# A change to a kernel

A Trainium2 kernel in Tile for eight cores. Each change is traced through the code before it is run; then its result is given, and at the end why.

## The inputs

From the reference program:

~~~python
kernel_name = 'mk_decoder_preln_d1_seqx_r4_195fe3'
~~~

The reference program's inputs, by name, type and shape, before any split over the cores:

~~~text
x: bfloat16 [16, 128, 1024]
ctx_4096: bfloat16 [16, 128, 1024]
L0_attn_Wq: bfloat16 [1024, 1024]
L0_attn_Wk: bfloat16 [1024, 256]
L0_attn_Wv: bfloat16 [1024, 256]
L0_attn_Wo: bfloat16 [1024, 1024]
L0_ffn_W_res: bfloat16 [16, 1024]
L0_ffn_W_pre: bfloat16 [4, 1024]
L0_ffn_W_post: bfloat16 [4, 1024]
L0_ffn_H_res_base: bfloat16 [4, 4]
L0_ffn_H_pre_base: bfloat16 [4]
L0_ffn_H_post_base: bfloat16 [4]
L0_ffn_gate: bfloat16 [1]
L0_ffn_W_branch: bfloat16 [256, 256]
~~~

## The kernel

This version passes the check below.

~~~python
import numpy as np
import ml_dtypes
from concourse import mybir
from concourse import replica_groups as rg
F32 = mybir.dt.float32
BF = mybir.dt.bfloat16
ALU = mybir.AluOpType
AF = mybir.ActivationFunctionType
X = mybir.AxisListType.X
NEG = -1.0e9
CORES = [list(range(8))]
SPLIT = 49
THR = 46
EV = {'vO1', 'WT11', 'vFo11', 'qn00', 'kT0', 'nT11', 'po10', 'r2q10', 'xT00', 'qT10', 'W11', 'x100', 'kT1', 'x101', 'qf00', 'qn10', 'pe11', 'r2q01', 'xT11', 'cT11', 'nT00', 'WT00', 'vFo01', 'kn0', 'A10', 'qT00', 'W00', 'po01'}
PR = dict(kv0=28.5, q00=28.5, att00=29, q01=28.5, att01=29, ctx0=29.5, wo0=28.5, kv1=29.5, q10=29, att10=29.5, q11=29.5, att11=28.5, ctx1=30.5, wo1=27, xat00=28, xat01=29.5, ffa0=30, xat10=29.5, xat11=29, ffa1=30, wc=30.5, nat00=27.5, xbt00=29, nat01=28, xbt01=29, nat10=29.5, xbt10=29.5, nat11=28.5, xbt11=30)
def input_shard_spec():
    s = (("core_a", "core_b", "hbm"), None, None)
    return {"x": s, "ctx_4096": s}
def _consts():
    n = 128
    t = np.arange(n)
    I = np.eye(n)
    def fwd(freqs, even):
        m = np.zeros((n, n))
        ang = 2 * np.pi * np.outer(t, freqs) / n
        m[:, :64] = np.cos(ang)
        m[:, 64:] = -np.sin(ang)
        if even:
            m[:, 64] = (-1.0) ** t
        return m
    fe = np.arange(64)
    fo = np.arange(64) + 0.5
    Fe, Fo = fwd(fe, True), fwd(fo, False)
    def inv(freqs, even, conj_first, scale):
        g1 = np.zeros((n, n))
        g2 = np.zeros((n, n))
        ang = 2 * np.pi * np.outer(freqs, t) / n
        c, s = np.cos(ang) * 2 / n, np.sin(ang) * 2 / n
        g1[:64], g1[64:] = c, c
        sgn = 1.0 if conj_first else -1.0
        g2[:64], g2[64:] = sgn * s, -sgn * s
        if even:
            g1[0] = 1.0 / n
            g1[64] = (-1.0) ** t / n
            g2[0] = 0
            g2[64] = 0
        return g1 * scale, g2 * scale
    G1, G2 = inv(fe, True, True, 1.0)
    Ge1, Ge2 = inv(fe, True, False, 0.5)
    Go1, Go2 = inv(fo, False, False, 0.5)
    D = I.copy()
    D[127, :] -= 1.0
    sel = np.zeros((n, n))
    sel[127, :] = 1.0
    invf = 1.0 / (500000.0 ** (np.arange(0, 32, 2) / 32.0))
    ang = np.outer(t, invf)
    cos = np.concatenate([np.cos(ang)] * 2, axis=1)
    sin = np.concatenate([-np.sin(ang), np.sin(ang)], axis=1)
    mN = np.where(t[None, :] > t[:, None], NEG, 0.0)
    def rep4(m):
        c = np.zeros((n, 4, n))
        for rho in range(4):
            for a in range(4):
                c[32 * rho : 32 * rho + 32, a] = m[32 * a : 32 * a + 32]
        return c.reshape(n, 4 * n)
    first = dict(ident=I, cos=cos, sin=sin)
    masks = dict(mC=rep4(mN), mCT=rep4(mN.T))
    second = dict(DFe=D @ Fe, DFo=D @ Fo, Fe=Fe, Fo=Fo, G1=G1, G2=G2, Ge1=Ge1, Ge2=Ge2, Go1=Go1, Go2=Go2, sel=sel)
    return first, masks, second
def kernel(tc, ins, outs):
    nc = tc.nc
    V, S, T, G = nc.vector, nc.scalar, nc.tensor, nc.gpsimd
    out = outs[0]
    first, masks, second = _consts()
    pools = []
    def bfarr(d):
        return np.concatenate([d[k] for k in d], axis=1).astype(ml_dtypes.bfloat16)
    import contextlib
    with contextlib.ExitStack() as es:
        cp = es.enter_context(tc.sbuf_pool(name="cp", bufs=1))
        wk = es.enter_context(tc.sbuf_pool(name="wk", bufs=2))
        w8 = es.enter_context(tc.sbuf_pool(name="w8", bufs=8))
        w4 = es.enter_context(tc.sbuf_pool(name="w4", bufs=4))
        big = es.enter_context(tc.sbuf_pool(name="big", bufs=1))
        wqp = es.enter_context(tc.sbuf_pool(name="wqp", bufs=2))
        psB = es.enter_context(tc.psum_pool(name="psB", bufs=1))
        NB = 8
        slots = [0.0] * NB
        sid = {}
        now = [0.0]
        def pb(dt=F32):
            w = 512 if dt == F32 else 1024
            k = min((s, i) for i, s in enumerate(slots) if s is not None)[1]
            t = psB.tile([128, w], dt, name="pb", tag="pb%d" % k)
            sid[id(t)] = (k, t)
            slots[k] = None
            return t
        def rel(t):
            slots[sid.pop(id(t))[0]] = now[0]
        def mm(o, l, r, start, stop, **kw):
            T.matmul(o, l, r, start=start, stop=stop, skip_group_check=True, **kw)
        def ecopy(key, o, i, n, lat):
            on_v = key in EV
            yield ("V" if on_v else "S"), ((62 + n) / 0.96 - 1 if on_v else 52 + n * 0.836), lat
            (V.tensor_copy if on_v else S.copy)(o, i)
        def etm(key, o, i0, i1, n, lat):
            on_g = key in EV
            yield ("G" if on_g else "V"), (100 + 2 * n if on_g else (66 + n / 2) / 0.96), lat
            (G if on_g else V).tensor_tensor(o, i0, i1, op=ALU.mult)
        S.preload_act_table_set("natural_log_exp_and_others")
        eps = cp.tile([128, 2], F32, name="eps")
        V.memset(eps[:, 0:1], 1e-5)
        V.memset(eps[:, 1:2], 1e-5 * 1.1920929e-07)
        wz = cp.tile([128, 512], BF, name="wz")
        V.memset(wz[:], 1.0)
        x = cp.tile([128, 2, 1024], BF, name="x")
        for b in range(2):
            nc.sync.dma_start(x[:, b], ins["x"][b])
        cst1 = cp.tile([128, sum(v.shape[1] for v in first.values())], BF, name="cst1")
        c1 = nc.inline_tensor(bfarr(first), name="cst_first")
        G.dma_start(cst1[:], c1[:, :])
        base = cp.tile([128, 25], BF, name="base")
        G.dma_start(base[:, 0:16], ins["L0_ffn_H_res_base"][:, :].flatten().partition_broadcast(128))
        G.dma_start(base[:, 16:20], ins["L0_ffn_H_pre_base"][:].partition_broadcast(128))
        G.dma_start(base[:, 20:24], ins["L0_ffn_H_post_base"][:].partition_broadcast(128))
        G.dma_start(base[:, 24:25], ins["L0_ffn_gate"][:].partition_broadcast(128))
        cst2 = cp.tile([128, sum(v.shape[1] for v in second.values())], BF, name="cst2")
        c2 = nc.inline_tensor(bfarr(second), name="cst_second")
        cstm = cp.tile([128, 1024], BF, name="cstm")
        cm_ = nc.inline_tensor(bfarr(masks), name="cst_masks")
        C = {}
        for tl, dd in ((cst1, first), (cstm, masks), (cst2, second)):
            o = 0
            for k, v in dd.items():
                C[k] = tl[:, o : o + v.shape[1]]
                o += v.shape[1]
        ident = C["ident"]
        wkv = cp.tile([128, 8, 512], BF, name="wkv")
        for a in range(2):
            for i, k in enumerate(("k", "v")):
                wv = ins["L0_attn_W" + k][:, :].rearrange("(a p) n -> p a n", p=128)
                nc.sync.dma_start(wkv[:, 4 * a : 4 * a + 4, 256 * i : 256 * i + 256], wv[:, 4 * a : 4 * a + 4])
        wqv = ins["L0_attn_Wq"][:, :].rearrange("(a p) n -> p a n", p=128)
        wqs = [wqp.tile([128, 8, 512], BF, name="wq") for h in range(2)]
        for h in range(2):
            for a in range(2):
                nc.sync.dma_start(wqs[h][:, 4 * a : 4 * a + 4], wqv[:, 4 * a : 4 * a + 4, 512 * h : 512 * h + 512])
            if h == 0:
                nc.sync.dma_start(cstm[:], cm_[:, :])
        nc.sync.dma_start(cst2[:], c2[:, :])
        ctx = cp.tile([128, 2, 1024], BF, name="ctx")
        for b in range(2):
            nc.sync.dma_start(ctx[:, b], ins["ctx_4096"][b])
        wo = big.tile([128, 8, 1024], BF, name="wo", offset=0)
        wov = ins["L0_attn_Wo"][:, :].rearrange("(a p) n -> p a n", p=128)
        for a in range(2):
            nc.sync.dma_start(wo[:, 4 * a : 4 * a + 4], wov[:, 4 * a : 4 * a + 4])
        wb = cp.tile([128, 2, 256], BF, name="wb")
        nc.sync.dma_start(wb[:], ins["L0_ffn_W_branch"][:, :].rearrange("(a p) n -> p a n", p=128))
        wc = cp.tile([24, 1024], BF, name="wc")
        nc.sync.dma_start(wc[0:16], ins["L0_ffn_W_res"][:, :])
        nc.sync.dma_start(wc[16:20], ins["L0_ffn_W_pre"][:, :])
        nc.sync.dma_start(wc[20:24], ins["L0_ffn_W_post"][:, :])
        vO = cp.tile([128, 2, 8, 40], BF, name="vO")
        G.memset(vO[:], 1.0)
        warm = pb()
        for _ in range(10):
            mm(warm[:], wz[:, 0:128], wz[:], True, True)
        rel(warm)
        def ln_fin_t(st, tag):
            yield "V", 81, 130
            mv = wk.tile([128, 2], F32, name="mv" + tag)
            V.bn_aggr(mv[:], st[:])
            yield "S", 188, 130
            lv = wk.tile([128, 1], F32, name="lv" + tag)
            S.activation(lv[:], mv[:, 1:2], AF.Ln, bias=eps[:, 0:1])
            yield "S", 94, 150
            rs = wk.tile([128, 1], F32, name="rs" + tag)
            S.activation(rs[:], lv[:], AF.Exp, scale=-0.5)
            return mv[:, 0:1], rs
        xT = [cp.tile([128, 8, 128], BF, name="xT%d" % b) for b in range(2)]
        def t_ln(b):
            st = wk.tile([128, 2, 6], F32, name="st")
            for h in range(2):
                yield "V", 602, 130
                V.bn_stats(st[:, h], x[:, b, 512 * h : 512 * h + 512])
            mean, rs = yield from ln_fin_t(st, "1")
            xh = wk.tile([128, 1024], BF, name="xh", tag="xh")
            yield "V", 456, 150
            V.tensor_scalar(xh[:], x[:, b], mean, rs[:], ALU.subtract, ALU.mult)
            def half(h, pt):
                yield from ecopy("xT%d%d" % (b, h), xT[b][:, 4 * h : 4 * h + 4].rearrange("p k t -> p (k t)"), pt[:, 0:512], 512, 200)
                rel(pt)
            for h in range(2):
                yield "P", 240, 0, 1
                pt = pb(BF)
                for k in range(4):
                    T.transpose(pt[:, 128 * k : 128 * k + 128], xh[:, 512 * h + 128 * k : 512 * h + 128 * k + 128], ident)
                yield "spawn", "h%d" % h, half(h, pt), 0
            yield "join", "h0"
            yield "join", "h1"
        qT = cp.tile([128, 8, 256], BF, name="qT")
        kT = cp.tile([128, 2, 256], BF, name="kT")
        def rope(key, q, n):
            t = w4.tile([128, 2, 512], BF, name="rt", tag="ta")
            w = 16 * n
            h3 = lambda ap: ap.rearrange("p (h d) -> p h d", d=32)
            q3, t1, t2 = h3(q), h3(t[:, 0, 0 : 32 * n]), h3(t[:, 1, 0 : 32 * n])
            cb = C["cos"].unsqueeze(1).to_broadcast([128, n, 32])
            sb = C["sin"].unsqueeze(1).to_broadcast([128, n, 32])
            yield from etm("r1" + key, t1, q3, cb, 2 * w, 0 if "r1" + key not in EV else 200)
            yield from etm("r2" + key, t2[:, :, 0:16], q3[:, :, 16:32], sb[:, :, 0:16], w, 0)
            yield from etm("r2" + key, t2[:, :, 16:32], q3[:, :, 0:16], sb[:, :, 16:32], w, 200)
            return t
        def proj(b, w, t0):
            for h in range(2):
                yield "at", t0 + 1600 * h
                yield "P", 1052, 0, 1 - h
                if h == 0:
                    p = pb()
                for a in range(4 * h, 4 * h + 4):
                    mm(p[:], xT[b][:, a], w[:, a], a == 0, a == 7)
            return p
        def t_kv(b):
            bs = slice(128 * b, 128 * b + 128)
            p = yield from proj(b, wkv, 5500)
            kn = w4.tile([128, 512], BF, name="kn", tag="tq")
            yield from ecopy("kn%d" % b, kn[:, 0:256], p[:, 0:256], 256, 150)
            yield from ecopy("vO%d" % b, vO[:, b, :, 0:32], p[:, 256:512].rearrange("p (g d) -> p g d", g=8), 256, 0)
            rel(p)
            t = yield from rope("k%d" % b, kn[:, 0:256], 8)
            yield "P", 270, 0, 1
            pr = pb()
            for h in range(2):
                for i in range(2):
                    mm(pr[:, 128 * h : 128 * h + 128], t[:, i, 128 * h : 128 * h + 128], ident, i == 0, i == 1)
            yield from ecopy("kT%d" % b, kT[:, :, bs], pr[:, 0:256].rearrange("p (h t) -> p h t", h=2), 256, 200)
            rel(pr)
        def t_q(b, hf):
            bs = slice(128 * b, 128 * b + 128)
            p = yield from proj(b, wqs[hf], 8700 + 4000 * hf)
            qn = w4.tile([128, 512], BF, name="qn", tag="tq")
            yield from ecopy("qn%d%d" % (b, hf), qn[:].rearrange("p (j r d) -> p j r d", j=4, r=4), p[:].rearrange("p (r j d) -> p j r d", j=4, r=4), 512, 150)
            rel(p)
            t = yield from rope("q%d%d" % (b, hf), qn[:], 16)
            yield "P", 540, 0, 1
            pr = pb()
            for j in range(4):
                for i in range(2):
                    mm(pr[:, 128 * j : 128 * j + 128], t[:, i, 128 * j : 128 * j + 128], ident, i == 0, i == 1)
            yield from ecopy("qT%d%d" % (b, hf), qT[:, 4 * hf : 4 * hf + 4, bs], pr[:].rearrange("p (j t) -> p j t", j=4), 512, 200)
            rel(pr)
        wcT = cp.tile([128, 8, 24], BF, name="wcT")
        g1 = cp.tile([128, 4], F32, name="g1")
        csum = cp.tile([128, 24], F32, name="csum")
        domg = cp.tile([128, 128], BF, name="domg")
        omg = cp.tile([128, 1], F32, name="omg")
        def t_wc():
            yield "P", 300, 0, 1
            pw = pb(BF)
            for k in range(8):
                T.transpose(pw[:, 24 * k : 24 * k + 24], wc[0:24, 128 * k : 128 * k + 128], ident[0:24, 0:24])
            yield "S", 210, 150
            S.copy(wcT[:], pw[:, 0:192].rearrange("p (k n) -> p k n", k=8))
            rel(pw)
            yield "P", 200, 0, 1
            ps = pb()
            for k in range(8):
                mm(ps[:, 0:24], wz[:, 0:128], wcT[:, k], k == 0, k == 7)
            yield "S", 80, 150
            S.copy(csum[:], ps[:, 0:24])
            rel(ps)
        def t_gate():
            yield "V", 70, 130
            V.tensor_scalar(g1[:, 0:1], base[:, 24:25], -80.0, None, ALU.max)
            yield "S", 94, 150
            S.activation(g1[:, 1:2], g1[:, 0:1], AF.Exp, scale=-1.0)
            yield "V", 70, 130
            V.tensor_scalar(g1[:, 2:3], g1[:, 1:2], 1.0, None, ALU.add)
            yield "V", 75, 130
            V.reciprocal(g1[:, 3:4], g1[:, 2:3])
            yield "V", 70, 130
            V.tensor_scalar(omg[:], g1[:, 3:4], -1.0, 1.0, ALU.mult, ALU.add)
            yield "G", 574, 0
            G.tensor_scalar(domg[:], ident, omg[:], None, ALU.mult)
        SC = 1.0 / np.sqrt(32.0)
        x1s, Hs = {}, {}
        nms = []
        for k in range(2):
            nm = cp.tile([128, 4, 4, 32], BF, name="negm%d" % k)
            G.memset(nm[:], 0.0)
            nms.append(nm)
        cxT = {b: wk.tile([128, 8, 128], BF, name="ctxT") for b in range(2)}
        def t_att(b, hf):
            bs = slice(128 * b, 128 * b + 128)
            ctxT = cxT[b]
            cx = w4.tile([128, 512], BF, name="cx", tag="tc")
            negm = nms[hf]
            PTs, pcs, pt = {}, {}, []
            def red(r):
                V.tensor_reduce(negm[:].rearrange("p b r c -> p (b r c)")[:, 32 * r : 32 * r + 388 : 129], pn[r][:].rearrange("p (j k) -> p j k", j=4), axis=X, op=ALU.max, negate=True)
                rel(pn[r])
            def ex(r):
                if r % 2 == 0:
                    PTs[r // 2] = w4.tile([128, 1024], BF, name="PT")
                S.activation(PTs[r // 2][:, 512 * (r % 2) : 512 * (r % 2) + 512], pt[r][:], AF.Exp, scale=SC)
                rel(pt[r])
            def av(rp):
                yield "P", 460, 0, 1
                pcs[rp] = pb()
                for ri in range(2):
                    r = 2 * rp + ri
                    for j in range(4):
                        o = 33 * (4 * ri + j)
                        c = 512 * ri + 128 * j
                        mm(pcs[rp][:, o : o + 33], PTs[rp][:, c : c + 128], vO[:, b, 4 * hf + r, 0:33], True, True)
                pc3 = pcs[rp][:, 0:264].rearrange("p (e d) -> p e d", e=8)
                yield "V", 120, 130
                r8 = w4.tile([128, 8], F32, name="r8")
                V.reciprocal(r8[:], pc3[:, :, 32])
                c0 = 256 * rp
                yield "V", 335, 200
                V.tensor_tensor(cx[:, c0 : c0 + 256].rearrange("p (e d) -> p e d", e=8), pc3[:, :, 0:32], r8[:].unsqueeze(2).to_broadcast([128, 8, 32]), op=ALU.mult)
                rel(pcs[rp])
            yield "P", 750, 0, 4
            pn = [pb() for r in range(4)]
            for a in range(4):
                for r in range(4):
                    rs = slice(32 * r, 32 * r + 32)
                    mm(pn[r][32 * a : 32 * a + 32].rearrange("p (j k) -> p j k", j=4), ident[rs, rs], C["mC"][rs, 128 * a : 128 * a + 128].unsqueeze(1).to_broadcast([32, 4, 128]), True, False, tile_position=(32 * r, 32 * a))
            for j in range(4):
                for r in range(4):
                    rs = slice(32 * r, 32 * r + 32)
                    mm(pn[r][:, 128 * j : 128 * j + 128], qT[rs, 4 * hf + j, bs], kT[rs, hf, bs], False, j == 3, tile_position=(32 * r, 0))
            yield "prio", "att%d%d" % (b, hf)
            for r in range(4):
                yield "V", 598, 200 if r == 3 else 0
                red(r)
            yield "P", 270, 0, 1
            tn = pb()
            for j in range(4):
                mm(tn[:, 128 * j : 128 * j + 128], negm[:, j].rearrange("p r c -> p (r c)"), ident, True, True)
            nT = w4.tile([128, 512], BF, name="nT", tag="te")
            yield from ecopy("nT%d%d" % (b, hf), nT[:], tn[:], 512, -400)
            now[0] += 400
            rel(tn)
            yield "P", 800, 0, 4
            for r in range(4):
                pt.append(pb())
            for a in range(4):
                for r in range(4):
                    rs = slice(32 * r, 32 * r + 32)
                    mm(pt[r][32 * a : 32 * a + 32].rearrange("p (j q) -> p j q", j=4), ident[rs, rs], C["mCT"][rs, 128 * a : 128 * a + 128].unsqueeze(1).to_broadcast([32, 4, 128]), True, False, tile_position=(32 * r, 32 * a))
            for r in range(4):
                rs = slice(32 * r, 32 * r + 32)
                mm(pt[r][:].rearrange("p (j q) -> p j q", j=4), kT[rs, hf, bs], qT[rs, 4 * hf : 4 * hf + 4, bs], False, False, tile_position=(32 * r, 0))
            yield "P", 300, 0
            for r in range(4):
                rs = slice(32 * r, 32 * r + 32)
                mm(pt[r][:], wz[rs, 0:128], nT[rs], False, True, tile_position=(32 * r, 0))
            yield "S", 480, 0
            ex(0)
            yield "S", 480, 0
            ex(1)
            yield "join", "/kv%d" % b
            yield "spawn", "a", av(0), 200
            yield "S", 480, 0
            ex(2)
            yield "S", 480, 0
            ex(3)
            yield "spawn", "b", av(1), 200
            yield "join", "a"
            yield "join", "b"
            yield "P", 240, 0, 1
            tp = pb(BF)
            for k in range(4):
                T.transpose(tp[:, 128 * k : 128 * k + 128], cx[:, 128 * k : 128 * k + 128], ident)
            yield from ecopy("cT%d%d" % (b, hf), ctxT[:, 4 * hf : 4 * hf + 4].rearrange("p a q -> p (a q)"), tp[:, 0:512], 512, 200)
            rel(tp)
        def t_wo(b):
            ctxT = cxT[b]
            x1 = wk.tile([128, 1024], BF, name="x1")
            st = wk.tile([128, 2, 6], F32, name="st")
            def ev(h, px):
                sl = slice(512 * h, 512 * h + 512)
                yield from ecopy("x1%d%d" % (b, h), x1[:, sl], px[:], 512, 150)
                rel(px)
                yield "V", 602, 130
                V.bn_stats(st[:, h], x1[:, sl])
            for h in range(2):
                sl = slice(512 * h, 512 * h + 512)
                for half in range(2):
                    yield "P", 1060 + 260 * (1 - half), 0, 1 - half
                    if half == 0:
                        px = pb()
                        mm(px[:], ident, x[:, b, sl], True, False)
                    for m in range(4 * half, 4 * half + 4):
                        mm(px[:], ctxT[:, m], wo[:, m, sl], False, m == 7)
                yield "spawn", "e%d" % h, ev(h, px), 0
            yield "join", "e0"
            yield "join", "e1"
            mean, rs = yield from ln_fin_t(st, "2")
            yield "V", 456, 200
            x2h = wk.tile([128, 1024], BF, name="x2h")
            V.tensor_scalar(x2h[:], x1[:], mean, rs[:], ALU.subtract, ALU.mult)
            x1s[b] = (x1, x2h)
        Vs = {}
        Vsp = [cp.tile([128, 2, 2, 1024], BF, name="Vsp%d" % b) for b in range(2)]
        for b in range(2):
            for h in range(2):
                for i, nm in enumerate(("Fe", "Fo")):
                    Vs[nm, b, h] = Vsp[b][:, i, 0, 512 * h : 512 * h + 512]
                    Vs[nm + "2", b, h] = Vsp[b][:, i, :, 512 * h : 512 * h + 512]
        def t_ctx(b):
            for h in range(2):
                for nm in ("Fe", "Fo"):
                    yield "P", 263, 0, 1
                    p = pb()
                    mm(p[:], C["D" + nm], ctx[:, b, 512 * h : 512 * h + 512], True, True)
                    yield from ecopy("v%s%d%d" % (nm, b, h), Vs[nm, b, h], p[:], 512, 0)
                    rel(p)
            yield "D", 0, 3200
            nc.sync.dma_start(Vsp[b][0:64, :, 1], Vsp[b][64:128, :, 0])
            nc.sync.dma_start(Vsp[b][64:128, :, 1], Vsp[b][0:64, :, 0])
        def t_xat(b, h):
            x1, x2h = x1s[b]
            sl = slice(512 * h, 512 * h + 512)
            yield "P", 263, 0, 1
            p = pb()
            mm(p[:], C["Fe"], x2h[:, sl], True, True)
            qf = w4.tile([128, 512], BF, name="qf", tag="tq")
            yield from ecopy("qf%d%d" % (b, h), qf[:], p[:], 512, 150)
            rel(p)
            A = w4.tile([128, 2, 512], BF, name="A", tag="ta")
            yield from etm("A%d%d" % (b, h), A[:], qf[:].unsqueeze(1).to_broadcast([128, 2, 512]), Vs["Fe2", b, h], 1024, 200)
            yield "P", 600, 0, 1
            p = pb()
            for c in range(4):
                cs = slice(128 * c, 128 * c + 128)
                mm(p[:, cs], A[:, 0, cs], C["G1"], True, False)
                mm(p[:, cs], A[:, 1, cs], C["G2"], False, True)
            co = w4.tile([128, 4, 128], F32, name="co")
            yield from ecopy("co%d%d" % (b, h), co[:].rearrange("p c l -> p (c l)"), p[:], 512, 150)
            rel(p)
            T9 = w4.tile([128, 4, 9], F32, name="T9")
            R = w4.tile([128, 4, 128], F32, name="R")
            for c in range(4):
                yield "V", 205, 0
                V.max(T9[:, c, 0:8], co[:, c])
            for c in range(4):
                yield "V", 205, 130 if c == 3 else 0
                V.match_replace(R[:, c], T9[:, c, 0:8], co[:, c], -3.0e38)
            yield "V", 602, 130
            V.tensor_reduce(T9[:, :, 8], R[:], axis=X, op=ALU.max)
            d9 = w4.tile([128, 4, 9], F32, name="d9")
            yield "V", 110, 130
            V.tensor_tensor(d9[:], T9[:], T9[:, :, 0:1].to_broadcast([128, 4, 9]), op=ALU.subtract)
            M = w4.tile([128, 4, 128], BF, name="M", tag="tm")
            E = w4.tile([128, 4, 128], BF, name="E", tag="te")
            def mask():
                yield "V", 602, 130
                V.tensor_tensor(M[:], co[:], T9[:, :, 8:9].to_broadcast([128, 4, 128]), op=ALU.is_ge)
            yield "spawn", "m", mask(), 300
            yield "S", 125, 150
            e9 = w4.tile([128, 4, 9], F32, name="e9")
            S.activation(e9[:], d9[:], AF.Exp)
            yield "V", 106, 150
            s9 = w4.tile([128, 4], F32, name="s9")
            V.tensor_reduce(s9[:], e9[:], axis=X, op=ALU.add)
            yield "S", 97, 150
            l9 = w4.tile([128, 4], F32, name="l9")
            S.activation(l9[:], s9[:], AF.Ln)
            yield "V", 73, 150
            nb = w4.tile([128, 4], F32, name="nb")
            V.scalar_tensor_tensor(nb[:], T9[:, :, 0], -1.0, l9[:], ALU.mult, ALU.subtract)
            for c in range(4):
                yield "S", 293, 150 if c == 3 else 0
                S.activation(E[:, c], co[:, c], AF.Exp, bias=nb[:, c : c + 1])
            yield "prio", "xbt%d%d" % (b, h)
            yield "join", "m"
            W = w4.tile([128, 4, 128], BF, name="W", tag="tw")
            yield from etm("W%d%d" % (b, h), W[:], E[:], M[:], 512, 200)
            yield "P", 240, 0, 1
            pt = pb(BF)
            for c in range(4):
                T.transpose(pt[:, 128 * c : 128 * c + 128], W[:, c], ident)
            WT = w4.tile([128, 512], BF, name="WT", tag="tc")
            yield from ecopy("WT%d%d" % (b, h), WT[:], pt[:, 0:512], 512, 200)
            rel(pt)
            yield "P", 530, 0, 2
            ps = []
            for f in ("e", "o"):
                p = pb()
                mm(p[:], C["F" + f], WT[:], True, True)
                ps.append(p)
            prs = {}
            def prod(fi, f):
                wf = w4.tile([128, 512], BF, name="wf", tag="tq")
                yield from ecopy("wf%s%d%d" % (f, b, h), wf[:], ps[fi][:], 512, 150)
                rel(ps[fi])
                prs[f] = w4.tile([128, 2, 512], BF, name="pr", tag="ta")
                yield from etm("p%s%d%d" % (f, b, h), prs[f][:], wf[:].unsqueeze(1).to_broadcast([128, 2, 512]), Vs["F" + f + "2", b, h], 1024, 200)
            yield "spawn", "e", prod(0, "e"), 0
            yield "spawn", "o", prod(1, "o"), 0
            yield "join", "e"
            yield "P", 1050, 0, 1
            px = pb()
            mm(px[:], C["sel"], ctx[:, b, sl], True, False)
            mm(px[:], ident, x1[:, sl], False, False)
            for i in (1, 2):
                mm(px[:], C["Ge%d" % i], prs["e"][:, i - 1], False, False)
            yield "join", "o"
            yield "P", 530, 0
            for i in (1, 2):
                mm(px[:], C["Go%d" % i], prs["o"][:, i - 1], False, i == 2)
            if (b, "x2") not in Hs:
                Hs[b, "x2"] = wk.tile([128, 1024], BF, name="x2", tag="xh")
                Hs[b, "st"] = wk.tile([128, 2, 6], F32, name="st")
            yield from ecopy("x2%d%d" % (b, h), Hs[b, "x2"][:, sl], px[:], 512, 150)
            rel(px)
            if (b, "x2T") not in Hs:
                Hs[b, "x2T"] = wk.tile([128, 1024], BF, name="x2T", bufs=2)
            x2T = Hs[b, "x2T"]
            def tr():
                yield "P", 240, 0, 1
                pt = pb(BF)
                for k in range(4):
                    T.transpose(pt[:, 128 * k : 128 * k + 128], Hs[b, "x2"][:, 512 * h + 128 * k : 512 * h + 128 * k + 128], ident)
                yield from ecopy("xt%d%d" % (b, h), x2T[:, sl], pt[:, 0:512], 512, 200)
                rel(pt)
            yield "spawn", "t", tr(), 0
            yield "V", 602, 130
            V.bn_stats(Hs[b, "st"][:, h], Hs[b, "x2"][:, sl])
            yield "join", "t"
        def t_ffa(b):
            x2 = Hs[b, "x2"]
            x2T = Hs[b, "x2T"]
            kk = wk.tile([128, 2, 4, 4], F32, name="kk")
            G.memset(kk[:], 0.0)
            mv = wk.tile([128, 2], F32, name="mv3")
            yield "V", 81, 130
            V.bn_aggr(mv[:], Hs[b, "st"][:])
            al = wk.tile([128, 4], F32, name="al")
            yield "S", 188, 130
            S.activation(al[:, 0:1], mv[:, 1:2], AF.Ln, bias=eps[:, 1:2], scale=1.0 + 1.1920929e-07)
            yield "S", 94, 150
            S.activation(al[:, 1:2], al[:, 0:1], AF.Exp, scale=-0.5)
            yield "P", 300, 0, 1
            pl = pb()
            for k in range(8):
                mm(pl[:, 0:24], x2T[:, 128 * k : 128 * k + 128], wcT[:, k], k == 0, k == 7)
            yield "V", 70, 130
            V.scalar_tensor_tensor(al[:, 2:3], mv[:, 0:1], -1.0, al[:, 1:2], ALU.mult, ALU.mult)
            L0 = wk.tile([128, 24], F32, name="L0")
            yield "V", 154, 130
            V.scalar_tensor_tensor(L0[:], csum[:], al[:, 2:3], base[:, 0:24], ALU.mult, ALU.add)
            L = wk.tile([128, 24], F32, name="L")
            yield "V", 154, 130
            V.scalar_tensor_tensor(L[:], pl[:, 0:24], al[:, 1:2], L0[:], ALU.mult, ALU.add)
            rel(pl)
            Hs[b, "L"] = (L, mv)
            yield "mark", "L%d" % b
            L4 = L[:, 0:16].rearrange("p (i j) -> p i j", i=4)
            rm = wk.tile([128, 4], F32, name="rm")
            yield "V", 85, 130
            V.tensor_reduce(rm[:], L4, axis=X, op=ALU.max)
            Z1 = wk.tile([128, 4, 4], F32, name="Z1")
            yield "V", 85, 130
            V.tensor_tensor(Z1[:], L4, rm[:].unsqueeze(2).to_broadcast([128, 4, 4]), op=ALU.subtract)
            cm = wk.tile([128, 4], F32, name="cm")
            yield "V", 85, 130
            V.tensor_reduce(cm[:], Z1[:].rearrange("p i j -> p j i"), axis=X, op=ALU.max)
            W = wk.tile([128, 4, 4], F32, name="Wz")
            yield "V", 85, 130
            V.scalar_tensor_tensor(W[:], cm[:].unsqueeze(1).to_broadcast([128, 4, 4]), -3.7, Z1[:], ALU.add, ALU.max)
            WT = W[:].rearrange("p i j -> p j i")
            dd = wk.tile([128, 2, 4, 3], F32, name="dd")
            yield "V", 85, 0
            V.tensor_tensor(dd[:, 0], W[:, :, 0:3], W[:, :, 1:4], op=ALU.subtract)
            yield "V", 85, 130
            V.tensor_tensor(dd[:, 1], WT[:, :, 0:3], WT[:, :, 1:4], op=ALU.subtract)
            vr = wk.tile([128, 4, 4], F32, name="vr")
            yield "S", 107, -107
            S.activation(vr[:], W[:, 3].unsqueeze(1).to_broadcast([128, 4, 4]), AF.Exp, scale=10.0)
            de = wk.tile([128, 2, 4, 3], F32, name="de")
            yield "V", 91, 130
            V.tensor_tensor(de[:], dd[:], dd[:, :, 3:4].to_broadcast([128, 2, 4, 3]), op=ALU.subtract)
            yield "S", 113, 150
            S.activation(kk[:, :, :, 1:4], de[:], AF.Exp, scale=10.0)
            Hs[b] = dict(W=W, kr=kk[:, 0], kc=kk[:, 1], vr=vr)
        def t_pp(b):
            x2 = Hs[b, "x2"]
            L, mv = Hs[b, "L"]
            lv = wk.tile([128, 1], F32, name="lv3")
            yield "S", 188, 130
            S.activation(lv[:], mv[:, 1:2], AF.Ln, bias=eps[:, 0:1])
            rs = wk.tile([128, 1], F32, name="rs3")
            yield "S", 94, 150
            S.activation(rs[:], lv[:], AF.Exp, scale=-0.5)
            nmr = wk.tile([128, 1], F32, name="nmr3")
            yield "V", 70, 130
            V.scalar_tensor_tensor(nmr[:], mv[:, 0:1], -1.0, rs[:], ALU.mult, ALU.mult)
            x3 = wk.tile([128, 1024], BF, name="x3")
            for h in range(2):
                yield "S", 670, 200
                S.activation(x3[:, 512 * h : 512 * h + 512], x2[:, 512 * h : 512 * h + 512], AF.Identity, scale=rs[:], bias=nmr[:])
            L2 = L[:, 16:24].rearrange("p (i j) -> p i j", i=2)
            rm = wk.tile([128, 2], F32, name="rm2")
            yield "V", 80, 130
            V.tensor_reduce(rm[:], L2, axis=X, op=ALU.max)
            Z = wk.tile([128, 2, 4], F32, name="Z2")
            yield "V", 80, 130
            V.tensor_tensor(Z[:], L2, rm[:].unsqueeze(2).to_broadcast([128, 2, 4]), op=ALU.subtract)
            E = wk.tile([128, 2, 4], F32, name="E2")
            yield "S", 100, 150
            S.activation(E[:], Z[:], AF.Exp)
            r1 = wk.tile([128, 2], F32, name="r1")
            yield "V", 80, 130
            V.tensor_reduce(r1[:], E[:], axis=X, op=ALU.add)
            r2 = wk.tile([128, 2], F32, name="r2")
            yield "V", 85, 130
            V.reciprocal(r2[:], r1[:])
            hpp = wk.tile([128, 8], F32, name="hpp")
            yield "V", 80, 130
            V.tensor_tensor(hpp[:].rearrange("p (i j) -> p i j", i=2), E[:], r2[:].unsqueeze(2).to_broadcast([128, 2, 4]), op=ALU.mult)
            W = Hs[b]["W"]
            A = wk.tile([128, 4, 4], F32, name="A1")
            yield "V", 85, 130
            V.tensor_tensor(A[:], W[:], W[:, 3:4].to_broadcast([128, 4, 4]), op=ALU.subtract)
            B = wk.tile([128, 4, 4], F32, name="B1")
            yield "V", 85, 130
            V.tensor_tensor(B[:], A[:], A[:, :, 3:4].to_broadcast([128, 4, 4]), op=ALU.subtract)
            Pe = wk.tile([128, 4, 4], F32, name="Pe")
            yield "S", 107, 150
            S.activation(Pe[:], B[:], AF.Exp, scale=10.0)
            Pg = wk.tile([128, 4, 4], F32, name="Pg")
            yield "V", 85, 130
            V.tensor_scalar(Pg[:], Pe[:], g1[:, 3:4], None, ALU.mult)
            dpre = wk.tile([128, 4, 128], BF, name="dpre")
            dpost = wk.tile([128, 4, 128], BF, name="dpost")
            for n in range(4):
                yield "S", 293, 200
                S.activation(dpre[:, n], ident, AF.Copy, scale=hpp[:, n : n + 1])
            yield "P", 460, 0, 1
            pp = pb()
            for c in range(2):
                for n in range(4):
                    mm(pp[:, 128 * c : 128 * c + 128], x3[:, 256 * n + 128 * c : 256 * n + 128 * c + 128], dpre[:, n], n == 0, n == 3)
            for n in range(4):
                yield "S", 293, 200
                S.activation(dpost[:, n], ident, AF.Copy, scale=hpp[:, 4 + n : 5 + n])
            xp = wk.tile([128, 256], BF, name="xp")
            yield from ecopy("xp%d" % b, xp[:], pp[:, 0:256], 256, 200)
            rel(pp)
            yield "P", 260, 0, 1
            py = pb()
            for c in range(2):
                mm(py[:, 0:256], xp[:, 128 * c : 128 * c + 128], wb[:, c], c == 0, c == 1)
            y = wk.tile([128, 256], BF, name="y")
            yield from ecopy("y%d" % b, y[:], py[:, 0:256], 256, 200)
            rel(py)
            Hs[b].update(x2=x2, x3=x3, y=y, dpost=dpost, Pg=Pg)
            if b == 1:
                for i in range(4):
                    for j in range(4):
                        yield "G", 574, 0
                        G.tensor_scalar(dP[i][:, j], ident, Pg[:, i, j : j + 1], None, ALU.mult)
        dP = [cp.tile([128, 4, 128], BF, name="dP%d" % i) for i in range(4)]
        bsb = [cp.tile([128, 256], F32, name="bsb%d" % i) for i in range(4)]
        def t_sink(b):
            kr, kc, v = Hs[b]["kr"], Hs[b]["kc"], Hs[b]["vr"]
            fl = "p i j -> p (i j)"
            def recip(d, s, it):
                sb = s[:, :, 3].unsqueeze(1).to_broadcast([128, 4, 4])
                if b == 0 and it >= SPLIT:
                    yield "V", 119, 0
                    V.reciprocal(d[:, 0:2], sb[:, 0:2])
                    yield "V", 119, 127
                    V.reciprocal(d[:, 2:4], sb[:, 2:4])
                else:
                    yield "V", 169, 127
                    V.reciprocal(d[:], sb)
            for it in range(50):
                s1 = wk.tile([128, 4, 4], F32, name="s1")
                yield "V", 82, 127
                V.tensor_tensor_scan(s1[:].rearrange(fl), kr.rearrange(fl), v[:].rearrange(fl), initial=0.0, op0=ALU.mult, op1=ALU.add)
                ur = wk.tile([128, 4, 4], F32, name="ur")
                yield from recip(ur, s1, it)
                s2 = wk.tile([128, 4, 4], F32, name="s2")
                if b == 1 and it == 49:
                    yield "spawn", "w49", warmup(ur, it), 0
                yield "V", 82, 127
                V.tensor_tensor_scan(s2[:].rearrange(fl), kc.rearrange(fl), ur[:].rearrange(fl), initial=0.0, op0=ALU.mult, op1=ALU.add)
                if it == 49 and b == 0:
                    T1 = wk.tile([128, 4, 4], F32, name="T1")
                    yield "V", 85, 0
                    V.tensor_tensor(T1[:], Hs[b]["Pg"][:], ur[:, 0].unsqueeze(2).to_broadcast([128, 4, 4]), op=ALU.mult)
                v = wk.tile([128, 4, 4], F32, name="vn")
                yield from recip(v, s2, it)
                if b == 1 and 45 <= it < 49:
                    yield "spawn", "w%d" % it, warmup(v, it), 0
            if b == 1:
                Hs[b].update(ur=ur, v=v)
                return
            H2 = wk.tile([128, 4, 4], F32, name="H2")
            yield "V", 85, 130
            V.tensor_tensor(H2[:], T1[:], v[:], op=ALU.mult)
            Hs[b]["H2"] = H2
        wps = []
        def warmup(v, it):
            wu = wk.tile([128, 16], BF, name="wu")
            yield "S", 107, 150
            S.copy(wu[:], v[:].rearrange("p i j -> p (i j)"))
            yield "P", 650, 0, 0 if wps else 1
            if not wps:
                wps.append(pb())
            for _ in range({45: 3, 46: 3, 47: 2, 48: 2, 49: 1}[it]):
                mm(wps[0][0:16, :], wu[:], wz[:], True, True)
            if it == 49:
                rel(wps[0])
        mine = {(b, i): cp.tile([128, 256], BF, name="mine%d%d" % (b, i)) for b in range(2) for i in range(4)}
        def t_base(b):
            x2, x3, y, dpost = (Hs[b][k] for k in ("x2", "x3", "y", "dpost"))
            yield "P", 1290, 0, 4
            Hs[b]["pos"] = [pb() for i in range(4)]
            for i in range(4):
                po = Hs[b]["pos"][i]
                mm(po[:, 0:256], ident, x2[:, 256 * i : 256 * i + 256], True, False)
                mm(po[:, 0:256], domg[:], x3[:, 256 * i : 256 * i + 256], False, False)
                mm(po[:, 0:256], dpost[:, i], y[:], False, b == 1)
            if b == 1:
                for i in range(4):
                    yield "S", 265, 150
                    S.copy(bsb[i][:], Hs[b]["pos"][i][:, 0:256])
                    rel(Hs[b]["pos"][i])
        def t_ffb0(b):
            x3, H2, pos = (Hs[b][k] for k in ("x3", "H2", "pos"))
            dgs = [w4.tile([128, 4, 128], BF, name="dg", tag="tm") for i in range(4)]
            def mix(i):
                yield "P", 860, 0
                for j in range(4):
                    mm(pos[i][:, 0:256], dgs[i][:, j], x3[:, 256 * j : 256 * j + 256], False, j == 3)
                yield "S", 265, 0
                S.copy(mine[b, i][:], pos[i][:, 0:256])
                rel(pos[i])
            def dg(e, i_s):
                for i in i_s:
                    for j in range(4):
                        yield e, dict(V=163, S=293, G=574)[e], 0
                        s = H2[:, i, j : j + 1]
                        if e == "S":
                            S.activation(dgs[i][:, j], ident, AF.Copy, scale=s)
                        else:
                            (V if e == "V" else G).tensor_scalar(dgs[i][:, j], ident, s, None, ALU.mult)
                    yield "spawn", "m%d" % i, mix(i), 200
                for i in i_s:
                    yield "join", "m%d" % i
            work = dict(S=(0, 1), G=(3,), V=(2,))
            for e in work:
                yield "spawn", e, dg(e, work[e]), 0
            for e in work:
                yield "join", e
        def t_ffb1(b):
            x3, ur, v = (Hs[b][k] for k in ("x3", "ur", "v"))
            xv = [wk.tile([128, 256], BF, name="xv%d" % j, bufs=1) for j in range(4)]
            pos = {}
            def scale(e, j):
                xj, vj = x3[:, 256 * j : 256 * j + 256], v[:, 0, j : j + 1]
                if e == "V":
                    yield "V", 195, 150
                    V.tensor_scalar(xv[j][:], xj, vj, None, ALU.mult)
                else:
                    yield "S", 430, 150
                    S.activation(xv[j][:], xj, AF.Copy, scale=vj)
            def mix(i, js):
                yield "P", 107 * len(js), 0, 0 if i in pos else 1
                if i not in pos:
                    pos[i] = pb()
                for j in js:
                    mm(pos[i][:, 0:256], dP[i][:, j], xv[j][:], j == 0, j == 2)
            def evac(i):
                yield "V", 391, 0
                V.scalar_tensor_tensor(mine[b, i][:], pos[i][:, 0:256], ur[:, 0, i : i + 1], bsb[i][:], ALU.mult, ALU.add)
                rel(pos[i])
            for j in range(4):
                yield "spawn", "x%d" % j, scale("VVVS"[j], j), 0
            yield "join", "x0"
            yield from mix(0, (0,))
            yield from mix(1, (0,))
            yield "join", "x1"
            yield "join", "x3"
            yield "join", "x2"
            for i in range(4):
                yield from mix(i, (1, 3, 2) if i < 2 else (0, 1, 3, 2))
                yield "spawn", "e%d" % i, evac(i), 170
            for i in range(4):
                yield "join", "e%d" % i
        every = big.tile([128, 8, 2, 1024], BF, name="every", offset=0)
        orr = out[:, :, :].rearrange("(r b) p n -> b p r n", b=2)
        ccs = []
        def t_send(b):
            yield "G", 100, 0
            if b == 0:
                ccs.append(es.enter_context(tc.collective(replica_groups=CORES, shared_outs=[every[:]], sems=12)))
            cc = ccs[0]
            for arm in tc.SwitchCoreId([mybir.EngineType.Pool, mybir.EngineType.SP], n=128):
                rank = arm.logical % 8
                dst = rg.logical_to_physical_core_id(arm.logical - rank, arm.node_id_4)
                peer = rg.CoreAddress.from_physical(dst)
                def eng(r):
                    return rg.get_dma_mask_from_physical(rg.logical_to_physical_core_id(arm.logical - rank + r, arm.node_id_4), dst)
                def cnt(r):
                    return bin(eng(r)).count("1")
                def sem(i, near):
                    return cc.sems[i if b == 0 else 4 + 4 * near + i]
                order = (2, 0, 3, 1) if b == 0 else (0, 1, 2, 3)
                def recv(i):
                    sl = slice(256 * i, 256 * i + 256)
                    for near in (0,) if b == 0 else (1, 0):
                        rs = [r for r in range(1, 8) if b == 0 or (cnt(r) == 16) == near]
                        if not rs:
                            continue
                        runs = []
                        for r in rs:
                            if runs and runs[-1][1] == r:
                                runs[-1][1] = r + 1
                            else:
                                runs.append([r, r + 1])
                        cc.wait_inc(sem(i, near), sum(cnt(r) for r in rs), acquire=[every[:, lo:hi, b, sl] for lo, hi in runs])
                        for lo, hi in runs:
                            nc.sync.dma_start(orr[b][:, lo:hi, sl], every[:, lo:hi, b, sl])
                for k, i in enumerate(order):
                    sl = slice(256 * i, 256 * i + 256)
                    if rank:
                        cc.remote_dma(every[:, rank, b, sl], mine[b, i][:], remote_sem=sem(i, cnt(rank) == 16), pid=peer.pnc, routing_id=peer.rid, dma_engine_mask=eng(rank))
                    else:
                        nc.sync.dma_start(out[b][:, sl], mine[b, i][:])
                        if k:
                            recv(order[k - 1])
                if rank == 0 and b == 0:
                    cc.wait_entry_barrier(synchronizes=[])
                if rank == 0:
                    recv(order[3])
        tasks, active, done = {}, [], {}
        free = {}
        seq = [0]
        def task(name, fn, args=(), deps=(), at=0, prio=50):
            tasks[name] = (fn, args, list(deps), at, prio)
        def start(name, gen, ready, prio):
            seq[0] += 1
            t = [ready, prio, seq[0], name, gen, None]
            active.append(t)
            advance(t)
        def jn(t, r):
            return r[1][1:] if r[1][0] == "/" else t[3] + "/" + r[1]
        def advance(t):
            r = next(t[4], None)
            while r is not None and r[0] in ("spawn", "join", "mark", "prio", "at"):
                if r[0] == "spawn":
                    start(t[3] + "/" + r[1], r[2], t[0] + r[3], t[1])
                elif r[0] == "at":
                    t[0] = max(t[0], r[1])
                elif r[0] == "prio":
                    t[1] = PR[r[1]]
                elif r[0] == "mark":
                    done[r[1]] = t[0]
                else:
                    k = jn(t, r)
                    if k not in done:
                        break
                    t[0] = max(t[0], done[k])
                r = next(t[4], None)
            t[5] = r
            if r is None:
                active.remove(t)
                done[t[3]] = t[0]
        task("gate", t_gate, at=9600, prio=99)
        task("wc", t_wc, at=28000, prio=PR["wc"])
        for b in range(2):
            pr = lambda k: PR["%s%d" % (k, b)]
            task("ln%d" % b, t_ln, (b,), at=1670 + 760 * b, prio=-2 + b)
            task("kv%d" % b, t_kv, (b,), ["ln%d" % b], prio=pr("kv"))
            for hf in range(2):
                task("q%d%d" % (b, hf), t_q, (b, hf), ["ln%d" % b], prio=PR["q%d%d" % (b, hf)])
                task("att%d%d" % (b, hf), t_att, (b, hf), ["kv%d" % b, "q%d%d" % (b, hf)], 11200, PR["nat%d%d" % (b, hf)])
            task("ctx%d" % b, t_ctx, (b,), at=16000 + 2000 * b, prio=pr("ctx"))
            task("wo%d" % b, t_wo, (b,), ["att%d0" % b, "att%d1" % b], prio=pr("wo"))
            for h in range(2):
                task("xat%d%d" % (b, h), t_xat, (b, h), ["wo%d" % b, "ctx%d" % b], prio=PR["xat%d%d" % (b, h)])
            task("ffa%d" % b, t_ffa, (b,), ["xat%d0" % b, "xat%d1" % b, "wc"], prio=pr("ffa"))
            task("pp%d" % b, t_pp, (b,), ["ffa%d" % b], prio=80)
            task("base%d" % b, t_base, (b,), ["pp%d" % b, "gate"], prio=81)
            task("sink%d" % b, t_sink, (b,), ["ffa%d" % b], prio=75 - 5 * b)
            task("ffb%d" % b, (t_ffb0, t_ffb1)[b], (b,), ["sink%d" % b, "base%d" % b], prio=60 + b)
            task("send%d" % b, t_send, (b,), ["ffb%d" % b, "send0"][: 1 + b], prio=90)
        ET = mybir.EngineType
        es.enter_context(tc.manual_schedule(engines={ET.PE, ET.Activation, ET.DVE}))
        log = []
        SLACK = 0
        while tasks or active:
            for name in list(tasks):
                fn, args, deps, at, prio = tasks[name]
                if all(d in done for d in deps):
                    del tasks[name]
                    start(name, fn(*args), max([at] + [done[d] for d in deps]), prio)
            cand, weak, again = [], [], False
            held = []
            for t in sorted(active, key=lambda t: (t[1], t[2])):
                r = t[5]
                if r[0] == "join":
                    if jn(t, r) in done:
                        t[0] = max(t[0], done[jn(t, r)])
                        advance(t)
                        again = True
                        break
                    continue
                st = max(t[0], free.get(r[0], 0))
                if len(r) > 3 and r[3]:
                    fs = sorted(s for s in slots if s is not None)
                    k = r[3] + sum(n for rt, n in held if rt <= st)
                    st0 = max(st, fs[r[3] - 1] if len(fs) >= r[3] else 1e18)
                    st = max(st, fs[k - 1] if len(fs) >= k else 1e18)
                    held.append((t[0], r[3]))
                    if st0 < 1e18:
                        weak.append((st0, t[1], t[2], t))
                if st < 1e18:
                    cand.append((st, t[1], t[2], t))
            if again:
                continue
            cand = cand or weak
            s1 = next((c[0] for c in cand if c[3][3] == "sink1"), None)
            if s1 is not None:
                cand = [c for c in cand if c[3][5][0] != "V" or c[3][3] == "sink1" or c[1] < 60 or not c[0] <= s1 < c[0] + c[3][5][1] - THR]
            c0 = min(cand, key=lambda c: c[0])
            st, _, _, t = min((c for c in cand if c[3][5][0] == c0[3][5][0] and c[0] <= c0[0] + SLACK), key=lambda c: (c[1], c[2]))
            r = t[5]
            if r[0] == "P":
                gap = st - free.get("P", st)
                n = int((gap - 250) * 0.8 / 263) if gap < 7000 else 0
                if n > 0 and any(s is not None and s <= st - gap for s in slots):
                    p, keep = pb(), now[0]
                    for _ in range(n):
                        mm(p[:], wz[:, 0:128], wz[:], True, True)
                    now[0] = st - gap + 263 * n
                    rel(p)
                    now[0] = keep
            free[r[0]] = st + r[1]
            t[0] = st + r[1] + r[2]
            now[0] = t[0]
            log.append((st, r[0], r[1], t[3]))
            advance(t)
~~~

## The check

Each version is built for the chip and then run in the instruction-level simulator with its race detector on. The run must end, and the outputs must be finite and agree with the reference within bounds. A version can fail by a data race, a semaphore race, a deadlock, NaN or inf, wrong values, a read of memory that it has not written, or a refusal by the build. The simulator fills memory that was never written with NaN and refuses most reads of bytes that still belong to an earlier tile. Tile gives a tile its slot at its first write; tiles of one tag take their slots in the order in which the code first writes them, while other ready work may be reordered; a deadlock over slots is found when the kernel is built. The race detector takes semaphore waits and drains, with what follows from them, as order. Queue order serves between TensorE's matmuls and transposes, except in the row-tile case below; on another engine it does not order a compute instruction's write after an earlier compute instruction's read, whatever the distance. It also counts as data races, when nothing orders them, two engines on one PSUM bank and 32-partition quadrant, reads included; two matmuls from different row tiles of one tiling mode into one bank and quadrant; and two Pool instructions in which different Q7 cores both read or both write the same 16 partitions, the cores being counted from each operand's start partition. A wait on an engine's compute instruction covers its earlier compute instructions. Most reads of SBUF or PSUM bytes last written under another tensor's name are refused, padding included.

## Change 1, to the kernel above

~~~diff
--- before.py
+++ after.py
@@ -735,11 +735,13 @@
                     rel(Hs[b]["pos"][i])
         def t_ffb0(b):
             x3, H2, pos = (Hs[b][k] for k in ("x3", "H2", "pos"))
-            dgs = [w4.tile([128, 4, 128], BF, name="dg", tag="tm") for i in range(4)]
-            def mix(i):
-                yield "P", 860, 0
+            dgs = [[wk.tile([128, 128], BF, name="dg%d%d" % (i, j), bufs=1) for j in range(4)] for i in range(4)]
+            def mm1(i, j):
+                yield "P", 213, 0
+                mm(pos[i][:, 0:256], dgs[i][j][:], x3[:, 256 * j : 256 * j + 256], False, j == 3)
+            def evac(i):
                 for j in range(4):
-                    mm(pos[i][:, 0:256], dgs[i][:, j], x3[:, 256 * j : 256 * j + 256], False, j == 3)
+                    yield "join", "/ffb0/" + eng[i] + "/p%d%d" % (i, j)
                 yield "S", 265, 0
                 S.copy(mine[b, i][:], pos[i][:, 0:256])
                 rel(pos[i])
@@ -749,12 +751,14 @@
                         yield e, dict(V=163, S=293, G=574)[e], 0
                         s = H2[:, i, j : j + 1]
                         if e == "S":
-                            S.activation(dgs[i][:, j], ident, AF.Copy, scale=s)
+                            S.activation(dgs[i][j][:], ident, AF.Copy, scale=s)
                         else:
-                            (V if e == "V" else G).tensor_scalar(dgs[i][:, j], ident, s, None, ALU.mult)
-                    yield "spawn", "m%d" % i, mix(i), 200
+                            (V if e == "V" else G).tensor_scalar(dgs[i][j][:], ident, s, None, ALU.mult)
+                        yield "spawn", "p%d%d" % (i, j), mm1(i, j), 200
+                    yield "spawn", "m%d" % i, evac(i), 170
                 for i in i_s:
                     yield "join", "m%d" % i
+            eng = "SSVG"
             work = dict(S=(0, 1), G=(3,), V=(2,))
             for e in work:
                 yield "spawn", e, dg(e, work[e]), 0
@@ -801,7 +805,7 @@
         def t_send(b):
             yield "G", 100, 0
             if b == 0:
-                ccs.append(es.enter_context(tc.collective(replica_groups=CORES, shared_outs=[every[:]], sems=12)))
+                ccs.append(es.enter_context(tc.collective(replica_groups=CORES, shared_outs=[every[:]], sems=10)))
             cc = ccs[0]
             for arm in tc.SwitchCoreId([mybir.EngineType.Pool, mybir.EngineType.SP], n=128):
                 rank = arm.logical % 8
@@ -811,13 +815,13 @@
                     return rg.get_dma_mask_from_physical(rg.logical_to_physical_core_id(arm.logical - rank + r, arm.node_id_4), dst)
                 def cnt(r):
                     return bin(eng(r)).count("1")
+                order = (2, 0, 3, 1) if b == 0 else (0, 1, 2, 3)
                 def sem(i, near):
-                    return cc.sems[i if b == 0 else 4 + 4 * near + i]
-                order = (2, 0, 3, 1) if b == 0 else (0, 1, 2, 3)
+                    return cc.sems[5 * b + (4 if near and i == order[0] else i)]
                 def recv(i):
                     sl = slice(256 * i, 256 * i + 256)
-                    for near in (0,) if b == 0 else (1, 0):
-                        rs = [r for r in range(1, 8) if b == 0 or (cnt(r) == 16) == near]
+                    for near in ((1,), (0,)) if i == order[0] else ((0, 1),):
+                        rs = [r for r in range(1, 8) if (cnt(r) == 16) in near]
                         if not rs:
                             continue
                         runs = []
@@ -826,7 +830,7 @@
                                 runs[-1][1] = r + 1
                             else:
                                 runs.append([r, r + 1])
-                        cc.wait_inc(sem(i, near), sum(cnt(r) for r in rs), acquire=[every[:, lo:hi, b, sl] for lo, hi in runs])
+                        cc.wait_inc(sem(i, near[0]), sum(cnt(r) for r in rs), acquire=[every[:, lo:hi, b, sl] for lo, hi in runs])
                         for lo, hi in runs:
                             nc.sync.dma_start(orr[b][:, lo:hi, sl], every[:, lo:hi, b, sl])
                 for k, i in enumerate(order):
~~~

### Trace

1. The diff, hunk by hunk.
- Hunk 1: `dgs` goes from four `w4` tiles of tag `tm` to sixteen `wk` tiles `dg00`..`dg33`, [128,128] bf16, `bufs=1`. `mix` splits into `mm1(i, j)`, one matmul into PSUM tile `pos[i]`, and `evac(i)`, four joins and the copy to `mine[b, i]`.
- Hunk 2: the diagonal writes go to `dgs[i][j][:]`; `mm1` is spawned per `j`, `evac` per `i`; `eng = "SSVG"` is added.
- Hunk 3: the collective takes `sems=10` instead of 12.
- Hunk 4: `sem` becomes `5 * b + (4 if near and i == order[0] else i)`; `recv` splits near and far senders only for the first chunk.
- Hunk 5: `wait_inc` uses `sem(i, near[0])`.

2. Join names. Do the joins in `evac` name tasks that exist? `start(t[3] + "/" + r[1], ...)` names the `dg` tasks `ffb0/S`, `ffb0/G`, `ffb0/V`, and their children `ffb0/S/p00` and so on. `jn` strips the leading slash of `"/ffb0/" + eng[i] + "/p%d%d"`. `work = dict(S=(0, 1), G=(3,), V=(2,))` maps i=0,1 to S, i=2 to V, i=3 to G, which is "SSVG". `eng` is bound before the first spawn. All sixteen names resolve and the Python scheduler finishes.

3. Writers and readers of `dgs[i][j]`. Each tile is written whole by `S.activation(dgs[i][j][:], ident, AF.Copy, scale=s)` or by `tensor_scalar`, and `mm1(i, j)` is spawned only after that line, so the write is traced before the read. Each tag has one slot and one tile, so no slot is waited for. The Pool writes cover partitions 0–127 of four different SBUF tiles, with every operand starting at partition 0, so each Q7 core stays on its own partitions. Tag `tm` is left with the four `M` tiles for four slots.

4. Accumulation in `pos[i]`. `t_base` opens the group with `mm(po[:, 0:256], ident, x2[...], True, False)` and for b=0 holds the four banks. The new matmuls all have `start=False` on columns 0:256, whose written-bits that first matmul set. Each `i` has its own bank, so interleaving p00, p30, p20 clears nothing. Filler matmuls take a bank from `pb()`, which skips held slots. For one `i` the ready times rise with `j` and ties break on `seq`, so `j == 3` comes last. `S.copy(mine[b, i][:], pos[i][:, 0:256])` and `rel(pos[i])` follow all four joins; Tile draws the TensorE-to-ScalarE wait from that traced order.

5. Semaphore indices. For b=0, `order = (2, 0, 3, 1)`: chunk 2 near uses 4, chunk 2 far uses 2, chunks 0, 3, 1 use 0, 3, 1. For b=1, `order = (0, 1, 2, 3)`: chunk 0 near uses 9, chunk 0 far uses 5, chunks 1, 2, 3 use 6, 7, 8. These are ten distinct indices 0..9, inside `sems=10`.

6. Can a wait be met by the wrong increments? The Trainium skill's page "DMA: Bandwidth & Descriptors" warns that a partial count on a shared semaphore does not show which DMA landed. The sender uses `remote_sem=sem(i, cnt(rank) == 16)`.
- First chunk, `near=(1,)`: `True in (1,)` holds, `rs` is the 16-engine ranks, and the wait is on index 4 or 9 for 16·len(rs). Only those ranks raise it.
- First chunk, `near=(0,)`: the remaining ranks, on index 2 or 5, for the sum of their `cnt`.
- Other chunks, `near=(0, 1)`: `rs` = 1..7, one run [1,8), `sem(i, 0)` = 5b+i. Both kinds of sender land there, and the wait is for `sum(cnt(r) for r in rs)` over all seven.
Every semaphore has one wait, equal to the total of its increments, and `acquire` lists exactly the rows then copied to `orr`. No early pass and no unreachable count arise.

7. SBUF space. The growth is 16 × 256 = 4096 B per partition, and nothing shrinks, since `M` keeps `tm` at 4 × 1024. A rough total lies near the limit, so it is added in bytes, each tile padded to 32 B per partition and each tag counted `bufs` times.
- `cp`: eps 32, wz 1024, x 4096, cst1 384, base 64, cst2 2816, cstm 2048, wkv 8192, ctx 4096, wb 1024, wc 2048, vO 1280, xT 4096, qT 4096, kT 1024, wcT 384, g1 32, csum 96, domg 256, omg 32, negm 2048, Vsp 16384, dP 4096, bsb 4096, mine 4096: 67,840.
- `big`: `every` 32,768, with `wo` at the same offset 0. `wqp`: 16,384. `w8` has no tile.
- `w4`: ta, PT, co, R at 8192 each (32,768); tq, tc, te, tm, tw at 4096 each (20,480); T9, d9, e9 at 640 each (1920); r8, s9, l9, nb at 128 each (512): 55,680.
- `wk`: xh, ctxT, x1, x2h, x2T, x3 at 4096 each (24,576); dpre, dpost 4096; xp, y 2048; xv0–3 2048; kk 256; L0, L, dd, de at 192 each (768); st, Z1, Wz, vr, A1, B1, Pe, Pg, s1, ur, s2, T1, vn, H2 at 128 each (1792); twenty tags at 64 (mv1–3, lv1–3, rs1–3, nmr3, al, rm, cm, rm2, Z2, E2, r1, r2, hpp, wu: 1280): 36,864.

8. The total against the limit. Before the change: 67,840 + 32,768 + 16,384 + 55,680 + 36,864 = 209,536 B. The Trainium skill's page "SBUF — State Buffer" gives 224 KiB active less 16 KiB of descriptor scratch, about 208 KiB, that is 212,992 B. The passing version fits with 3456 B spare, which agrees with the count. After the change: 209,536 + 4096 = 213,632 B, which is 640 B too many. Is any pool freed earlier? All are entered on one `ExitStack` at the top and stay open together, so their sizes add. The padding in the sum comes to roughly 1270 B, more than the excess, so the finding rests on the 32-byte padding; the allocator's exact limit is not among the printed lines.

9. Weighing. The joins, the accumulation and the new semaphore map close in steps 2 to 6. The one fault found is the SBUF total, met at build time on every schedule and before any simulation. The margin is small and the limit is stated only approximately. Should the tiles fit after all, the riskiest new access is the merged wait for the later chunks, closed by `sum(cnt(r) for r in rs)` over all seven senders, and the version would pass. The forecast is a refusal by the build for lack of SBUF space.

Verdict before the run: the build refuses it (chance of passing: 22 in 100).

### Result

The version was refused by the build.

~~~text
ValueError: Not enough space for pool "wqp" with 16 kb per partition, max_allocated=0 in MemoryType.SB. There was 15.21875 kb per partition left
Pool allocated at kernel.py:100
~~~

## Trying a fix

Steps 7 and 8 found this fault: the sixteen `bufs=1` tiles add 4096 B, and "wqp" gets 15.21875 of its 16 kb, 800 B short instead of the counted 640. The diagonals need space already paid for: tag `tm`, four slots of 1024 B.

~~~diff
--- before.py
+++ after.py
@@ -736,8 +736,8 @@
         def t_ffb0(b):
             x3, H2, pos = (Hs[b][k] for k in ("x3", "H2", "pos"))
-            dgs = [[wk.tile([128, 128], BF, name="dg%d%d" % (i, j), bufs=1) for j in range(4)] for i in range(4)]
+            dgs = [w4.tile([128, 4, 128], BF, name="dg", tag="tm") for i in range(4)]
             def mm1(i, j):
                 yield "P", 213, 0
-                mm(pos[i][:, 0:256], dgs[i][j][:], x3[:, 256 * j : 256 * j + 256], False, j == 3)
+                mm(pos[i][:, 0:256], dgs[i][:, j], x3[:, 256 * j : 256 * j + 256], False, j == 3)
             def evac(i):
                 for j in range(4):
@@ -752,7 +752,7 @@
                         s = H2[:, i, j : j + 1]
                         if e == "S":
-                            S.activation(dgs[i][j][:], ident, AF.Copy, scale=s)
+                            S.activation(dgs[i][:, j], ident, AF.Copy, scale=s)
                         else:
-                            (V if e == "V" else G).tensor_scalar(dgs[i][j][:], ident, s, None, ALU.mult)
+                            (V if e == "V" else G).tensor_scalar(dgs[i][:, j], ident, s, None, ALU.mult)
                         yield "spawn", "p%d%d" % (i, j), mm1(i, j), 200
                     yield "spawn", "m%d" % i, evac(i), 170
~~~

The pools return to the sizes of the passing version, so `wqp` fits again. Each `mm1` still reads only the quarter written before it was spawned, and the four `dg` tiles follow the four `M` tiles over four slots, as before the change. The new risk is in what the refusal hid: the interleaved matmuls and the ten-semaphore map. Both were recounted, with one full-total wait per semaphore, so a pass is likely. Chance of passing: 88 in 100.

The patched version passed the check.

The run confirms that the patched version builds and passes in the simulator; it was not run on a chip. The patch cures the fault. It gives up the sixteen separate tiles, so the diagonals again take slots that the `M` tiles release; the per-`j` matmuls, the joins and the ten semaphores stay. No run tested those hunks singly. Tag `tw`, likewise four slots of 1024 B, was another place.

## Why change 1 failed

The deciding rule comes from the code and the message: all SBUF pools stay open on one `ExitStack`, so their sizes add, and the pool refused is the one that no longer fits, not necessarily the one that grew. Before the change, the `dg` tiles reused the four slots that the `M` tiles hold in tag `tm`, so the diagonals cost no space of their own.

On a chip. The build refuses this version, so no program exists and nothing reaches a chip.

The trace in hindsight. Steps 7 and 8 decided it, by the right cause; the pool sums recount correctly. Step 8 has two false figures: "640 B too many" is 800 B (16,384 − 15,584), and "3456 B spare" is 3296 B (4096 − 800). Both rested on taking the approximate 212,992 B as the limit, a doubt that step 8 flagged; with its sums, the message puts the room 160 B lower, at 212,832 B, and the printed lines do not show what holds those 160 B. The trace named no second fault. The patched version keeps the joins, the per-`j` matmuls and the ten-semaphore map of steps 2, 4, 5 and 6, and the simulator accepted them; the separate `wk` tiles of step 3 were not run.

To carry over. When a change moves tiles off a shared tag onto new names, check whether another tile still holds the old tag at full size; if so, the new tiles are pure growth. With all pools open together and SBUF nearly full, add the padded bytes per partition and treat 208 KiB as approximate.
